# A change to a kernel

A Trainium2 kernel in raw Bass. Each change is traced through the code before it is run; then its result is given, and at the end why.

## The inputs

From the reference program:

~~~python
kernel_name = 'mk_seq_postln_d1_jaxref_r4_9fe9e4'
~~~

The reference program's inputs, by name, type and shape:

~~~text
L0_attn_X: float32 [8, 512, 256]
L0_attn_Wq: float32 [512, 256]
L0_attn_Wk: float32 [512, 256]
L0_attn_Wv: float32 [512, 256]
L0_attn_Wo: float32 [256, 512]
L0_attn_lq1: float32 [16, 16]
L0_attn_lk1: float32 [16, 16]
L0_attn_lq2: float32 [16, 16]
L0_attn_lk2: float32 [16, 16]
L0_attn_rms_scale: float32 [32]
L0_ffn_norm_gamma: float32 [256]
L0_ffn_slot_norm_gamma: float32 [256]
L0_ffn_slot_embeds: float32 [8, 128, 256]
L0_ffn_w1: float32 [8, 256, 1024]
L0_ffn_b1: float32 [8, 1024]
L0_ffn_w2: float32 [8, 1024, 256]
L0_ffn_b2: float32 [8, 256]
~~~

## The kernel

This version passes the check below. Parts that the changes do not touch are left out, as marked.

~~~python
import numpy as np
import concourse.bass as bass
from concourse import mybir
from contextlib import ExitStack
F32 = mybir.dt.float32
F32R = mybir.dt.float32r
ALU = mybir.AluOpType
ACT = mybir.ActivationFunctionType
AX = mybir.AxisListType
DBG = None
NB, N, D = 8, 512, 256
H, DH, DV = 16, 16, 32
E, S, HID = 8, 128, 1024
M = E * S
HD = H * DV
P = 128
NT, DC, HG = N // P, D // P, HD // P
STEPS = 2 * HG
HC = HID // P
LAMBDA_INIT = 0.8
EPS = 1e-5
NEG = -1e30
# ... lines 23 to 29 stand in the diff
    assert not any(queues.values()), queues
    return out
def phase1_schedules():
    def score(s):
        return [("A", s, u) for u in range(10)]
    def exponentials(s):
        return [("B", s, u) for u in range(5)]
    def values(s):
# ... lines 38 to 44 stand in the diff
        turn += woven(STEP_ORDER, {
            "p": values(s - 1), "B": exponentials(s), "a": score(s + 2) if s + 2 < STEPS else [],
            "T": [("T", s + 1, 0)], "S": [("SQ", s // 2 - 1, 0)] if s and s % 2 == 0 else []})
    last = STEPS - 1
# ... lines 49 to 60 stand in the diff
U_UNITS = [x for x in TURN if x[0] == "SL" or (x[0] in ("PVS", "PVV") and x[2] == NT - 1)]
NW, NS, NU = len(W_UNITS), len(S_UNITS), len(U_UNITS)
assert NW % 2 == 0 and NS % 2 == 0 and NU % 2 == 0
assert W_FIRST[-2:] == W_UNITS[-2:]
def w_reader(unit):
    return W_READER[unit[0]]
def u_reader(unit):
    return "act" if unit[0] == "SL" or unit[1] % 2 == 0 else "dve"
def read_by(units, reader, who, upto):
    return sum(reader(x) == who for x in units[:upto])
# ... lines 71 to 78 left out
def layer(nc, t, out, stop_after=3):
    ctx = ExitStack()
    with ctx:
# ... lines 82 to 84 left out
        def place(name, shape, dt, at):
            size = 4 * int(np.prod(shape[1:]))
            return nc.alloc_sbuf_tensor_at(name, shape, dt, offset=at), at + (size + 31) // 32 * 32
        def keep(name, shape, dt=F32):
            tensor, top[0] = place(name, shape, dt, top[0])
            return tensor
        ident = keep("ident", [P, P])
        powers = keep("powers", [P, 8])
        eps_col = keep("eps_col", [P, 1])
# ... lines 94 to 101 stand in the diff
        w_o = [keep(f"w_o{hl}", [P, HG, D], F32R) for hl in range(2)]
        sn_t = [keep(f"sn_t{hl}", [P, DC, M], F32R) for hl in range(2)]
        gamma = keep("gamma", [P, D])
        q_stack = keep("q_stack", [P, H, N], F32R)
        k_stack = keep("k_stack", [P, H, N], F32R)
        v_sb = keep("v_sb", [P, NT, HD])
        xn_t = [keep(f"xn_t{hl}", [P, DC, N], F32R) for hl in range(2)]
        x_raw = keep("x_raw", [P, DC, N])
        x_res = keep("x_res", [P, NT, D])
        m_col = keep("m_col", [P, STEPS, 16])
        m_row = keep("m_row", [16, 2, P], F32R)
        stat = keep("stat", [P, NT, 6])
# ... lines 114 to 120 stand in the diff
        x_t, stage, on, disp, e_c, xn = [], [], [], [], [], []
        for hl in range(2):
            tensor, at = place(f"x_t{hl}", [P, DC, N], F32R, at)
            x_t.append(tensor)
        for k in range(3):
            tensor, at = place(f"stage{k}", [P, 2, N], F32R, at)
            stage.append(tensor)
        for hl in range(2):
            tensor, at = place(f"on{hl}", [P, HG, N], F32R, at)
# ... lines 130 to 133 left out
            tensor, at = place(f"disp{hl}", [P, NT, M], F32R, at)
            disp.append(tensor)
        for k in range(2):
            tensor, at = place(f"e_c{k}", [P, M], F32, at)
            e_c.append(tensor)
        assert at <= top[0]
        r_at = top[0]
# ... lines 141 to 147 stand in the diff
            tensor, a3 = place(f"xn{hl}", [P, NT, D], F32R, a3)
            xn.append(tensor)
        ed_t, a3 = place("ed_t", [P, 4, N], F32, a3)
        assert max(a2, a3) <= nc.sbuf_usable_end, (max(a2, a3), nc.sbuf_usable_end)
        raw_at = p_at
        w_qk_raw, raw_at = place("w_qk_raw", [P, 2, DC, HD], F32, raw_at)
        w_v_raw, raw_at = place("w_v_raw", [P, DC, HD], F32, raw_at)
        w_o_raw, raw_at = place("w_o_raw", [P, HG, D], F32, raw_at)
        slot_raw, raw_at = place("slot_raw", [P, E, D], F32, raw_at)
        slot_n, raw_at = place("slot_n", [P, E, D], F32, raw_at)
        slot_gamma, raw_at = place("slot_gamma", [P, D], F32, raw_at)
        rms_col, raw_at = place("rms_col", [P, 1], F32, raw_at)
        lam_in, raw_at = place("lam_in", [P, 4, HG, DH], F32, raw_at)
# ... lines 161 to 164 left out
        qk_scr = nc.dram_tensor("qk_scr", [2, 2, HD, N], F32, **({"kind": DBG} if DBG else {})).ap()
# ... lines 166 to 170 left out
        def lo_part(eng, lo, src, hi):
            return eng.tensor_tensor(lo, src, hi.bitcast(F32), ALU.subtract)
# ... lines 173 to 181 left out
        with nc.Block() as block:
# ... lines 183 to 189 left out
            def _(dve):
                v = nc.vector
                n = [0]
                def link(ins):
                    n[0] += 1
                    ins.then_inc(pro_dve, 1)
                    dve.wait_ge(pro_dve, n[0])
# ... lines 197 to 223 left out
                for e in range(E):
                    ins = v.scalar_tensor_tensor(slot_n[:, e], slot_raw[:, e], small[:, 16 + e:17 + e],
# ... lines 226 to 233 left out
            def _(pool):
# ... lines 235 to 237 left out
                nc.gpsimd.memset(small[:, 40:48], 0.5).then_inc(pro_pool, 1)
# ... lines 239 to 243 left out
            def _(act):
                act.wait_ge(pro_dve, 4)
                nc.scalar.activation(lam_sum[:], lam_sum[:], ACT.Exp).then_inc(pro_act, 1)
                for k, (c, g) in enumerate(SN_UNITS):
                    act.wait_ge(pro_pe, k + 1)
                    nc.scalar.activation(sn_t[0][:, c, 512 * g:512 * g + 512], sn_bank(k), ACT.Copy)\
                        .then_inc(pro_act, 1)
            @block.tensor
            def _(pe):
                pe.wait_ge(pro_dve, slot_ready)
                for k, (c, g) in enumerate(SN_UNITS):
                    for e in range(4):
# ... lines 256 to 266 stand in the diff
        stage_out = [sem(f"stage_out{k}") for k in range(3)]
        m_row_in = [sem(f"m_row_in{k}") for k in range(2)]
        slots_out = [sem(f"slots_out{k}") for k in range(DC)]
        ec_out = [sem(f"ec_out{k}") for k in range(2)]
        STAGE_USES = [len(range(k, 8, 3)) for k in range(3)]
        stacks = (q_stack, k_stack)
        STACK_PARTS = ((0, 0, 1), (0, 1, 0))
        def ahead(i):
            return isinstance(i, int)
        def w_seq(i, kind, a, b=0):
            return (W_FIRST if ahead(i) else W_UNITS).index((kind, a, b))
        def s_seq(kind, a, b=0):
            return S_UNITS.index((kind, a, b))
        def u_seq(kind, a, b=NT - 1):
# ... lines 281 to 283 left out
        def w_unit(i, n):
            return w_bank(n if ahead(i) else n + len(W_FIRST))
# ... lines 286 to 289 left out
        def w_made(i, n):
            return w_ready, n + 1 if ahead(i) else len(W_FIRST) + i * NW + n + 1
# ... lines 292 to 298 left out
        def w_by_act(i, n):
            return w_by(i, n, "act", w_act, W_ACT)
        def w_reused(i, n):
            return n >= 2 or not ahead(i)
        def w_free(i, n):
            before = (W_FIRST if ahead(i) else W_UNITS)[n - 2]
            by = w_by_dve if w_reader(before) == "dve" else w_by_act
            return by(i, max(n - 1, 0))
        def u_by_dve(i, n):
            return u_dve, i * U_DVE + read_by(U_UNITS, u_reader, "dve", n) + START
        def u_by_act(i, n):
            return u_act, i * U_ACT + read_by(U_UNITS, u_reader, "act", n) + START
        def u_free(i, n):
            by = u_by_dve if u_reader(U_UNITS[n - 2]) == "dve" else u_by_act
            return by(i, max(n - 1, 0))
        def s_by_act(i, n):
# ... lines 315 to 320 stand in the diff
                mm = nc.tensor.matmul
                def products(out, pairs):
                    for k, (stationary, moving) in enumerate(pairs):
                        last = mm(out, stationary, moving, start=k == 0, stop=k == len(pairs) - 1)
                    return last
                def turn(i, schedule):
                    for kind, a, b in schedule:
                        if kind == "QK":
                            qk, hg = a // HG, a % HG
                            if a == 0:
                                pe.wait_ge(xt_split, 2 * (i + 1) + 2)
                            n = w_seq(i, kind, a)
                            if w_reused(i, n):
                                pe.wait_ge(*w_free(i, n))
                            products(w_unit(i, n), [
                                (w_qk[x][:, qk, c, P * hg:P * hg + P], x_t[y][:, c, :])
                                for c in range(DC) for x, y in PARTS]).then_inc(w_ready, 1)
                        elif kind == "VP":
                            n = w_seq(i, kind, a)
                            if w_reused(i, n):
                                pe.wait_ge(*w_free(i, n))
                            products(w_unit(i, n), [
                                (x_t[x][:, c, P * a:P * a + P], w_v[y][:, c, :])
# ... lines 344 to 350 stand in the diff
                            r, hg = 64 * (a % 2), a // 2
                            for h, qt, col in A_PIECES[b]:
                                keys = P * (qt + 1)
                                last = mm(w_unit(i, n)[:, col:col + keys],
                                          q_stack[r:r + 49, 4 * hg + h, P * qt:P * qt + P],
                                          k_stack[r:r + 49, 4 * hg + h, 0:keys], start=True, stop=True)
                            last.then_inc(w_ready, 1)
                        elif kind == "T":
                            n = w_seq(i, kind, a)
                            if w_reused(i, n):
                                pe.wait_ge(*w_free(i, n))
                            pe.wait_ge(*w_by_dve(i, 0 if a == 1 else w_seq(i, "A", a, 9) + 1))
                            nc.tensor.transpose(w_unit(i, n)[0:16, 0:P], m_col[:, a, :], ident[:])\
                                .then_inc(w_ready, 1)
                        elif kind == "B":
# ... lines 366 to 369 left out
                            r, hg = 64 * (a % 2), a // 2
# ... lines 371 to 378 left out
                            last.then_inc(s_ready, 1)
                        elif kind in ("PVS", "PVV"):
                            n = u_seq(kind, a, NT - 1)
                            if b == 0:
                                pe.wait_ge(masked, i * 5 * STEPS + 5 * (a + 1))
                                pe.wait_ge(*u_free(i, n))
                            hg = a // 2
                            for h in range(4):
                                unit, col = p_piece(h, b)
                                q0 = P * b
                                stationary = (ones[:] if kind == "PVS" else
                                              v_sb[:, b, DV * (4 * hg + h):DV * (4 * hg + h) + DV])
                                last = mm(u_bank(n)[DV * h:DV * h + DV, q0:N], stationary,
                                          p_sb[a % 2][:, unit, col:col + N - q0],
                                          start=b == 0, stop=b == NT - 1, skip_group_check=True)
                            if b == NT - 1:
                                last.then_inc(u_ready, 1)
                        elif kind == "MS":
# ... lines 397 to 421 stand in the diff
                            if w_reused(i, n):
                                pe.wait_ge(*w_free(i, n))
                            if a == 0:
                                pe.wait_ge(on_ready, i * HG + HG)
                            for k in range(2):
                                qt = 2 * a + k
                                last = products(w_unit(i, n)[:, D * k:D * k + D], [
                                    (on[x][:, hg, P * qt:P * qt + P], w_o[y][:, hg, :])
                                    for hg in range(HG) for x, y in PARTS])
                            last.then_inc(w_ready, 1)
                        elif kind == "XNT":
                            n = w_seq(i, kind, a)
                            if w_reused(i, n):
                                pe.wait_ge(*w_free(i, n))
                            pe.wait_ge(xn_ready, 2 * i + 1)
# ... lines 437 to 439 left out
                            last.then_inc(w_ready, 1)
                        elif kind == "L2":
                            n = s_seq(kind, a)
                            pe.wait_ge(*s_free(i, n))
                            if a == 0:
                                pe.wait_ge(*w_by_dve(i, w_seq(i, "XNT", 1) + 1))
# ... lines 446 to 450 left out
                            last.then_inc(s_ready, 1)
                        elif kind == "L1":
# ... lines 453 to 458 left out
                            last.then_inc(s_ready, 1)
                        elif kind == "TD":
                            n = w_seq(i, kind, a)
                            if w_reused(i, n):
                                pe.wait_ge(*w_free(i, n))
# ... lines 464 to 467 left out
                            last.then_inc(w_ready, 1)
                        elif kind == "SL":
                            n = u_seq(kind, a, b)
                            pe.wait_ge(*u_free(i, n))
                            if b == 0:
                                pe.wait_ge(*w_by_dve(i, w_seq(i, "TD", 4 * a + 3) + 1))
                            if (a, b) == (0, 0):
                                pe.wait_ge(xn_ready, 2 * i + 2)
                            products(u_bank(n), [
                                (xn[x][:, k, P * b:P * b + P], disp[y][:, k, 512 * a:512 * a + 512])
                                for k in range(NT) for x, y in PARTS]).then_inc(u_ready, 1)
# ... lines 479 to 482 left out
            def _(sp):
                def turn(i, schedule):
                    for kind, a, b in schedule:
                        if kind == "XL":
                            if not ahead(i):
                                sp.wait_ge(xt_split, 2 * (i + 1))
                                sp.nop(nofuse=True)
                            sp.dma_start(x_raw[:], t["x_t"][bass.ds(i + 1, 1)].rearrange(
                                "o (c p) n -> p (o c) n", p=P)).then_inc(xt_in, 16)
                            if not ahead(i):
                                sp.dma_start(x_res[:], t["x"][bass.ds(i, 1)].rearrange(
# ... lines 494 to 514 stand in the diff
                            r = 64 * (a % 2) + 49
                            sp.dma_start(q_stack[r:r + 1, 4 * (a // 2):4 * (a // 2) + 4, :].bitcast(F32)
                                         .rearrange("p h (k n) -> p (h k) n", n=P),
                                         m_row[:, a % 2, :].bitcast(F32)).then_inc(m_row_in[a % 2], 16)
                        elif kind == "XNT" and a == 0:
                            sp.wait_ge(x_ready, i + 1)
                            sp.nop(nofuse=True)
                            sp.dma_start(x_scr[bass.ds(i, 1)].rearrange("o p k d -> p (o k) d"), x_res[:])\
                                .then_inc(x_out, 16)
                        elif kind == "SL":
                            sp.wait_ge(*u_by_act(i, u_seq(kind, a, b) + 1))
                            sp.nop(nofuse=True)
# ... lines 527 to 537 left out
                    sp.wait_ge(xn_ready, 2 * i + 2)
# ... lines 539 to 542 left out
                    for k in range(2):
                        sp.wait_ge(ec_out[k], 32 * i + 32)
                        sp.nop(nofuse=True)
                    sp.wait_ge(x_out, 16 * i + 16)
                    sp.nop(nofuse=True)
                turn(-1, FIRST)
                with sp.Fori(0, NB) as i:
                    turn(i, TURN)
                sp.wait_ge(m_row_in[0], 64 * NB + 16)
            @block.scalar
            def _(act):
                ac = nc.scalar.activation
                def turn(i, schedule):
                    for kind, a, b in schedule:
# ... lines 557 to 567 stand in the diff
                        elif kind == "T":
                            act.wait_ge(*w_made(i, n))
                            ac(m_row[:, a % 2, :], w_unit(i, n)[0:16, 0:P], ACT.Copy).then_inc(w_act, 1)
                        elif kind == "B":
                            n = s_seq(kind, a, b)
                            if b == 0 and a >= 2:
                                act.wait_ge(u_ready, i * NU + 2 * (a - 1))
                            act.wait_ge(s_ready, i * NS + n + 1)
                            ac(p_sb[a % 2][:, b, :], s_unit(n).rearrange("p k n -> p (k n)"), ACT.Exp,
                               scale=float(DH) ** -0.5).then_inc(s_done, 1)
                        elif kind in ("PVS", "PVV") and a % 2 == 0 and b == NT - 1:
                            n = u_seq(kind, a)
                            if kind == "PVS":
                                act.wait_ge(o_squared, i * HG + a // 2 + START)
                            act.wait_ge(u_ready, i * NU + n + 1)
                            ac(o_tmp[:, 0 if kind == "PVS" else 1, :], u_bank(n), ACT.Copy)\
                                .then_inc(u_act, 1)
                        elif kind == "SQ":
                            act.wait_ge(o_ready, i * HG + a + 1)
                            ac(o_sq[:, a, :], o_sq[:, a, :], ACT.Square, scale=EPS ** 0.5)
# ... lines 588 to 597 stand in the diff
                        elif kind == "L2":
                            n = s_seq(kind, a)
                            act.wait_ge(gneg_ready, i * 4 + a + 1)
                            for k in range(2):
                                mt = 2 * a + k
                                if mt >= 4:
                                    act.wait_ge(w_ready, i * NW + w_seq(i, "TD", mt - 4) + 1)
                                last = ac(ed_t[:, mt % 4, :], s_unit(n)[:, k, :], ACT.Exp,
                                          bias=small[:, 16 + mt:17 + mt],
                                          accum_out=small[:, 24 + mt:25 + mt])
                            last.then_inc(s_done, 1)
                        elif kind == "L1":
# ... lines 610 to 613 left out
                            ac(e_c[a % 2][:], s_unit(n).rearrange("p k n -> p (k n)"), ACT.Exp,
                               bias=small[:, 44 + a:45 + a],
                               accum_out=small[:, 48 + a:49 + a]).then_inc(s_done, 1)
                        elif kind == "TD":
                            if a == 0:
                                for k in range(3):
                                    act.wait_ge(stage_out[k], 16 * (i + 2) * STAGE_USES[k])
                            act.wait_ge(*w_made(i, n))
                            ac(disp[0][:, :, P * a:P * a + P], w_unit(i, n).rearrange("p (k m) -> p k m", m=P),
                               ACT.Copy).then_inc(td_hi, 1)
                        elif kind == "SL":
# ... lines 625 to 627 left out
                            act.wait_ge(u_ready, i * NU + n + 1)
                            ac(slots[:, b, :], u_bank(n), ACT.Copy).then_inc(u_act, 1)
# ... lines 630 to 635 left out
            def _(pool):
                g = nc.gpsimd
                def turn(i, schedule):
                    for kind, a, b in schedule:
                        if kind == "B":
                            pool.wait_ge(*s_by_act(i, s_seq(kind, a, b) + 1))
# ... lines 642 to 653 left out
                        elif kind == "SQ":
                            pool.wait_ge(squares, i * HG + a + 1)
                            g.tensor_tensor(o_sq[:, a, :], o_sq[:, a, :], o_tmp[:, 1, :], ALU.add)\
                                .then_inc(o_squared, 1)
                        elif kind == "WO" and a == 1:
# ... lines 659 to 663 left out
                            g.tensor_tensor(small[:, 4:8], small[:, 0:4], powers[:, 0:4], ALU.pow)\
                                .then_inc(rstd_ready, 1)
                            pool.wait_ge(sq_ready, i + 1)
                            g.tensor_tensor(small[:, 56:60], sumsq[:], powers[:, 4:8], ALU.pow)\
                                .then_inc(norm_ready, 1)
# ... lines 669 to 673 left out
            def _(dve):
                v = nc.vector
                LINKS = 24
                def turn(i, schedule):
                    n_links = [0]
                    def link(ins):
                        n_links[0] += 1
                        ins.then_inc(chain_d, 1)
                        dve.wait_ge(chain_d, i * LINKS + n_links[0])
                    for kind, a, b in schedule:
                        if kind in W_READER:
                            n = w_seq(i, kind, a, b)
                        if kind == "XS":
                            if not ahead(i):
                                dve.wait_ge(u_ready, i * NU + u_seq("PVV", STEPS - 2) + 1)
                            dve.wait_ge(xt_in, 16 * (i + 1) + 16)
                            v.tensor_copy(x_t[0][:], x_raw[:]).then_inc(xt_split, 1)
# ... lines 691 to 698 stand in the diff
                            dve.nop(nofuse=True)
                            for h, qt, col in A_PIECES[b]:
                                keys = P * (qt + 1)
                                last = v.tensor_tensor_reduce(
                                    out=w_unit(i, n)[:, col:col + keys], in0=w_unit(i, n)[:, col:col + keys],
                                    in1=mask_a[:, N - keys:N], scale=1.0, scalar=-3e38, op0=ALU.add,
                                    op1=ALU.max, accum_out=m_col[:, a, 4 * h + qt:4 * h + qt + 1])
                            last.then_inc(w_dve, 1)
                        elif kind == "PVS" and a % 2 and b == NT - 1:
                            n = u_seq(kind, a)
                            dve.wait_ge(*u_by_act(i, n))
                            dve.wait_ge(u_ready, i * NU + n + 1)
                            v.tensor_tensor(o_sq[:, a // 2, :], o_tmp[:, 0, :], u_bank(n), ALU.mult)
                            v.tensor_tensor(o_tmp[:, 1, :], o_tmp[:, 1, :], u_bank(n), ALU.mult)\
                                .then_inc(u_dve, 1)
                        elif kind == "PVV" and a % 2 and b == NT - 1:
                            n, hg = u_seq(kind, a), a // 2
                            dve.wait_ge(*u_by_dve(i, n))
                            dve.wait_ge(u_ready, i * NU + n + 1)
                            v.scalar_tensor_tensor(o_tmp[:, 0, :], u_bank(n), neg_lam[:, hg:hg + 1],
                                                   o_tmp[:, 0, :], ALU.mult, ALU.mult).then_inc(u_dve, 1)
                            dve.wait_ge(*u_by_dve(i, n + 1))
                            v.tensor_tensor(o_sb[:, hg, :], o_tmp[:, 0, :], o_tmp[:, 1, :], ALU.add)\
# ... lines 722 to 728 stand in the diff
                                .then_inc(w_dve, 1)
                            dve.wait_ge(*w_by_dve(i, n + 1))
                            link(v.tensor_copy(on[0][:, a, :], o_sb[:, a, :]))
                            lo_part(v, on[1][:, a, :], o_sb[:, a, :], on[0][:, a, :]).then_inc(on_ready, 1)
                        elif kind == "WO":
                            if a == 0:
                                dve.wait_ge(xres_in, 16 * i + 16)
                            dve.wait_ge(*w_made(i, n))
                            x2 = x_res[:, 2 * a:2 * a + 2, :]
                            v.tensor_tensor(x2, x2, w_unit(i, n).rearrange("p (k d) -> p k d", d=D), ALU.add)\
                                .then_inc(w_dve, 1)
                            dve.wait_ge(*w_by_dve(i, n + 1))
                            for k in range(2 * a, 2 * a + 2):
                                last = v.bn_stats(stat[:, k, :], x_res[:, k, :])
                            if a == 1:
                                link(last)
                                dve.nop(nofuse=True)
# ... lines 746 to 774 stand in the diff
                        elif kind == "L2":
                            n = s_seq(kind, a)
                            dve.wait_ge(s_ready, i * NS + n + 1)
                            link(v.reduce_max(small[:, 8 + 2 * a:10 + 2 * a], s_unit(n), AX.X))
                            v.tensor_scalar(small[:, 16 + 2 * a:18 + 2 * a], small[:, 8 + 2 * a:10 + 2 * a],
                                            -1.0, None, ALU.mult).then_inc(gneg_ready, 1)
                            dve.wait_ge(*s_by_act(i, n + 1))
                            link(v.reciprocal(small[:, 32 + 2 * a:34 + 2 * a],
                                              small[:, 24 + 2 * a:26 + 2 * a]))
                            for mt in (2 * a, 2 * a + 1):
                                v.tensor_scalar(ed_t[:, mt % 4, :], ed_t[:, mt % 4, :],
                                                small[:, 32 + mt:33 + mt], None, ALU.mult)\
                                    .then_inc(ed_ready, 1)
                        elif kind == "L1":
                            n = s_seq(kind, a)
                            dve.wait_ge(s_ready, i * NS + n + 1)
                            link(v.reduce_max(small[:, 40 + a:41 + a],
                                              s_unit(n).rearrange("p k n -> p (k n)"), AX.X))
                            v.tensor_scalar(small[:, 44 + a:45 + a], small[:, 40 + a:41 + a],
                                            -1.0, None, ALU.mult).then_inc(cneg_ready, 1)
                            dve.wait_ge(*s_by_act(i, n + 1))
                            link(v.reciprocal(small[:, 52 + a:53 + a], small[:, 48 + a:49 + a]))
                            v.tensor_scalar(e_c[a % 2][:], e_c[a % 2][:], small[:, 52 + a:53 + a], None,
                                            ALU.mult).then_inc(ec_ready, 1)
                        elif kind == "TD":
                            hi, lo = (disp[hl][:, :, P * a:P * a + P] for hl in range(2))
                            dve.wait_ge(td_hi, i * E + a + 1)
                            lo_part(v, lo, w_unit(i, n).rearrange("p (k m) -> p k m", m=P), hi)\
                                .then_inc(w_dve, 1)
                    assert ahead(i) or n_links[0] == LINKS, n_links[0]
                dve.sem_inc(u_dve, START)
# ... lines 806 to 853 left out
        with nc.Block() as block:
# ... lines 855 to 878 left out
            def _(pool):
                for k in range(2):
                    pool.dma_start(start_scr[k], ident[0:16, 0:16]).then_inc(eo_out[k], 16 * START)
# ... lines 882 to 892 left out
            def _(pe):
                mm = nc.tensor.matmul
# ... lines 895 to 940 left out
            def _(dve):
                v = nc.vector
                def split_raw(expert, k, q):
# ... lines 944 to 947 left out
                    lo_part(v, parts[k][1][:], raw[:], parts[k][0][:]).then_inc(raw_split, 1)
                def turn(i, more):
                    for kind, k, hf, u in PAIR_ORDER:
# ... lines 951 to 953 left out
                        elif kind == "H":
# ... lines 955 to 960 left out
                            lo_part(v, lo, src, hi).then_inc(h_split, 1)
# ... lines 962 to 1017 left out
        with nc.Block() as block:
# ... lines 1019 to 1061 left out
            def _(pe):
                mm = nc.tensor.matmul
# ... lines 1064 to 1087 left out
            def _(act):
                def work(batch, k, pair, order):
                    for kind, ahead_by, u in order:
                        b, kb, pb = batch + 1, 1 - k, pair + k
                        if kind == "ES":
                            act.wait_ge(eo_loaded[kb], 16 * pb + 16)
                            nc.scalar.activation(eo_p[kb][0][:], eo_in[kb][:], ACT.Copy).then_inc(eo_hi, 1)
# ... lines 1095 to 1100 left out
            def _(dve):
# ... lines 1102 to 1104 left out
                def work(batch, k, pair, order):
                    for kind, ahead_by, u in order:
                        b, kb, pb = batch + 1, 1 - k, pair + k
                        if kind == "ES":
                            dve.wait_ge(eo_hi, b + 1)
                            lo_part(v, eo_p[kb][1][:], eo_in[kb][:], eo_p[kb][0][:]).then_inc(eo_split, 1)
# ... lines 1111 to 1114 left out
                        elif kind == "Y":
# ... lines 1116 to 1119 left out
                            v.tensor_tensor(x, x, u_bank(u)[:, 0:D], ALU.add).then_inc(y_done, 1)
# ... lines 1121 to 1137 left out
def layouts(L0_attn_X, L0_attn_Wq, L0_attn_Wk, L0_attn_Wv, L0_attn_Wo, L0_attn_lq1, L0_attn_lk1,
# ... lines 1139 to 1143 left out
        return np.repeat(x.reshape(HG, 4, DH).transpose(1, 0, 2), DV, axis=0)
    rows = np.arange(P)
    arrays = {
        "x": L0_attn_X,
        "x_t": L0_attn_X.transpose(0, 2, 1)[list(range(NB)) + [0]],
        "w_qk": np.stack([tiled(L0_attn_Wq.T), tiled(L0_attn_Wk.T)], axis=1),
        "w_v": tiled(L0_attn_Wv.T), "w_o": tiled(L0_attn_Wo.T),
        "lam_in": np.stack([per_head(x) for x in (L0_attn_lq1, L0_attn_lq2, L0_attn_lk1, L0_attn_lk2)], 1),
        "rms_col": np.tile(L0_attn_rms_scale, 4)[:, None],
        "gamma": np.broadcast_to(L0_ffn_norm_gamma, (P, D)),
        "slot_gamma": np.broadcast_to(L0_ffn_slot_norm_gamma, (P, D)),
        "slot": L0_ffn_slot_embeds.transpose(1, 0, 2),
        "w1": L0_ffn_w1, "w2": L0_ffn_w2,
# ... lines 1157 to 1164 stand in the diff
    return {k: np.ascontiguousarray(v) for k, v in arrays.items()}
def kernel(**inputs):
    import concourse.bacc as bacc
    from concourse.bass_utils import run_bass_kernel_spmd
    nc = bacc.Bacc("TRN2", target_bir_lowering=False, num_devices=1)
    arrays = layouts(**{k: np.asarray(v) for k, v in inputs.items()})
    t = {k: nc.dram_tensor("in_" + k, v.shape, F32, kind="ExternalInput").ap() for k, v in arrays.items()}
    out = nc.dram_tensor("out", (NB, N, D), F32, kind="ExternalOutput").ap()
# ... lines 1173 to 1175 left out
~~~

## The check

Each version is built for the chip and then run in the instruction-level simulator with its race detector on. The run must end, and the outputs must be finite and agree with the reference within bounds. A version can fail by a data race, a semaphore race, a deadlock, NaN or inf, wrong values, a read of memory that it has not written, or a refusal by the build. The simulator fills memory that was never written with NaN and refuses most reads of bytes that still belong to an earlier tile.

## Change 1, to the kernel above

~~~diff
--- before.py
+++ after.py
@@ -23,7 +23,8 @@
 START = 1
 PARTS = ((0, 0), (0, 1), (1, 0))
 STEP_ORDER = "aBaBaapaBBTapBaSapapaapppp"
-LAST_ORDER = "pppppppBpXqqBqBBBppppppppqSqmqmmqmqmmvvwwvxx21v2DD2DD2fffDfsfDff1sf1DfffDfffffsfff1sfffff"
+LAST_ORDER = "pppppppBpXqqBqBBBppppppppqSqmqmqqmmmvmwwnvfffnfvfnxxf21v2DD2DD2fffDfsfDff1sf1DfffDfffffsfff1sfffff"
+QK_ORDER = [k for hg in range(HG) for k in (hg, HG + hg)]
 def woven(order, queues):
     queues = {letter: list(units) for letter, units in queues.items()}
     out = [queues[letter].pop(0) for letter in order if queues[letter]]
@@ -38,7 +39,7 @@
         return [(kind, s, j) for kind in ("PVS", "PVV") for j in range(NT)] if s >= 0 else []
     def units(kind, count):
         return [(kind, k, 0) for k in range(count)]
-    x_split, projections, v_units = [("XS", 0, 0)], units("QK", 2 * HG), units("VP", NT)
+    x_split, projections, v_units = [("XS", 0, 0)], [("QK", k, 0) for k in QK_ORDER], units("VP", NT)
     first = [("XL", 0, 0)] + x_split + projections + v_units + score(0) + score(1) + [("T", 0, 0)]
     turn = [("XL", 0, 0)]
     for s in range(STEPS - 1):
@@ -49,12 +50,12 @@
     turn += woven(LAST_ORDER, {
         "p": values(last - 1) + values(last), "B": exponentials(last), "S": [("SQ", HG - 1, 0)],
         "X": x_split, "q": projections, "v": v_units, "f": score(0) + score(1),
-        "m": units("MS", 1) + units("MT", 1) + units("MB", HG), "w": units("WO", 2),
+        "m": units("MS", 2) + units("MB", HG), "n": units("LN", 3), "w": units("WO", 2),
         "x": units("XNT", DC), "2": units("L2", 4), "1": units("L1", NT), "D": units("TD", E),
         "s": [("SL", a, b) for a in range(2) for b in range(DC)]})
     return first, turn + [("T", 0, 0)]
 FIRST, TURN = phase1_schedules()
-W_READER = {"QK": "dve", "VP": "act", "A": "dve", "T": "act", "MS": "act", "MT": "act", "MB": "dve",
+W_READER = {"QK": "dve", "VP": "act", "A": "dve", "T": "act", "MS": "act", "MB": "dve",
             "WO": "dve", "XNT": "dve", "TD": "dve"}
 W_FIRST, W_UNITS = ([x for x in units if x[0] in W_READER] for units in (FIRST, TURN))
 S_UNITS = [x for x in TURN if x[0] in ("B", "L2", "L1")]
@@ -94,8 +95,8 @@
         base = top[0]
         ones = keep("ones", [P, DV])
         mask_a = keep("mask_a", [P, N])
-        head_mean = keep("head_mean", [P, 4])
-        head_rows = keep("head_rows", [16, HG, P])
+        head_mean = keep("head_mean", [P, DV])
+        head_rows = keep("head_rows", [P, P])
         neg_lam = keep("neg_lam", [P, HG])
         w_qk = [keep(f"w_qk{hl}", [P, 2, DC, HD], F32R) for hl in range(2)]
         w_v = [keep(f"w_v{hl}", [P, DC, HD], F32R) for hl in range(2)]
@@ -114,7 +115,6 @@
         aggr = keep("aggr", [P, NT, 2])
         small = keep("small", [P, 64])
         sumsq = keep("sumsq", [P, NT])
-        r_rms = keep("r_rms", [P, NT * H])
         p_at = top[0]
         p_sb = [keep(f"p_sb{k}", [P, 5, 1024]) for k in range(2)]
         at = p_at
@@ -141,7 +141,6 @@
         o_sb, a2 = place("o_sb", [P, HG, N], F32, r_at)
         o_tmp, a2 = place("o_tmp", [P, 2, N], F32, a2)
         o_sq, a2 = place("o_sq", [P, HG, N], F32, a2)
-        r_row = nc.alloc_sbuf_tensor_at("r_row", [16, N], F32, offset=r_at + 4 * HG * N)
         xn_f, a3 = place("xn_f", [P, NT, D], F32, r_at)
         slots = nc.alloc_sbuf_tensor_at("slots", [P, DC, 512], F32, offset=r_at)
         for hl in range(2):
@@ -256,11 +255,11 @@
                         last = nc.tensor.transpose(sn_bank(k)[:, P * e:P * e + P],
                                                    slot_n[:, 4 * g + e, P * c:P * c + P], ident[:])
                     last.then_inc(pro_pe, 1)
-        (w_ready, w_dve, w_act, s_ready, s_done, u_ready, u_dve, u_act, xt_in, xt_split, qk_hi, stack_in,
+        (w_ready, w_dve, w_act, s_ready, s_done, u_ready, u_dve, u_act, xt_in, xt_split, qk_hi, stack_first, stack_rest,
          xres_in, masked, o_ready, squares, o_squared, r_ready, on_ready, stats_ready, rstd_ready, x_ready,
          sq_ready, norm_ready, xn_ready, xnt_hi, gneg_ready, ed_ready, td_hi, cneg_ready,
          ec_ready, x_out, chain_d, chain_p) = (sem(x) for x in (
-             "w_ready w_dve w_act s_ready s_done u_ready u_dve u_act xt_in xt_split qk_hi stack_in "
+             "w_ready w_dve w_act s_ready s_done u_ready u_dve u_act xt_in xt_split qk_hi stack_first stack_rest "
              "xres_in masked o_ready squares o_squared r_ready on_ready stats_ready rstd_ready x_ready "
              "sq_ready norm_ready xn_ready xnt_hi gneg_ready ed_ready td_hi cneg_ready "
              "ec_ready x_out chain_d chain_p").split())
@@ -315,6 +314,7 @@
             return s_done, i * NS + n + START
         def s_free(i, n):
             return s_by_act(i, max(n - 1, 0))
+        r_rms = o_sq[:, 0, :]
         with nc.Block() as block:
             @block.tensor
             def _(pe):
@@ -344,7 +344,9 @@
                                 for c in range(DC) for x, y in PARTS]).then_inc(w_ready, 1)
                         elif kind == "A":
                             if (a, b) == (0, 0):
-                                pe.wait_ge(stack_in, 192 * (i + 1) + 192)
+                                pe.wait_ge(stack_first, 192 * (i + 1) + 192)
+                            if (a, b) == (2, 0):
+                                pe.wait_ge(stack_rest, 192 * i + 192)
                             n = w_seq(i, kind, a, b)
                             if w_reused(i, n):
                                 pe.wait_ge(*w_free(i, n))
@@ -397,25 +399,17 @@
                             n = w_seq(i, kind, a)
                             pe.wait_ge(*w_free(i, n))
                             pe.wait_ge(o_squared, i * HG + HG + START)
-                            for k in range(NT):
-                                for hg in range(HG):
-                                    col = H * k + 4 * hg
-                                    last = mm(w_unit(i, n)[:, col:col + 4], o_sq[:, hg, P * k:P * k + P],
-                                              head_mean[:], start=True, stop=True)
-                            last.then_inc(w_ready, 1)
-                        elif kind == "MT":
-                            n = w_seq(i, kind, a)
-                            pe.wait_ge(*w_free(i, n))
-                            pe.wait_ge(r_ready, i + 1)
-                            for k in range(NT):
-                                last = nc.tensor.transpose(w_unit(i, n)[0:H, P * k:P * k + P],
-                                                           r_rms[:, H * k:H * k + H], ident[:])
+                            for hg in range(HG):
+                                last = mm(w_unit(i, n)[DV * hg:DV * hg + DV, 0:N // 2], head_mean[:],
+                                          o_sq[:, hg, N // 2 * a:N // 2 * a + N // 2],
+                                          start=True, stop=True, skip_group_check=True)
                             last.then_inc(w_ready, 1)
                         elif kind == "MB":
                             n = w_seq(i, kind, a)
                             pe.wait_ge(*w_free(i, n))
-                            pe.wait_ge(*w_by_act(i, w_seq(i, "MT", 0) + 1))
-                            mm(w_unit(i, n), head_rows[:, a, :], r_row[:], start=True, stop=True)\
+                            pe.wait_ge(r_ready, 2 * i + 2)
+                            rows = slice(DV * a, DV * a + DV)
+                            mm(w_unit(i, n), head_rows[rows, :], r_rms[rows, :], start=True, stop=True)\
                                 .then_inc(w_ready, 1)
                         elif kind == "WO":
                             n = w_seq(i, kind, a)
@@ -494,21 +488,24 @@
                                     "o (k p) d -> p (o k) d", p=P)).then_inc(xres_in, 16)
                         elif kind == "QK":
                             sp.wait_ge(*w_by_dve(i, w_seq(i, kind, a) + 1))
-                            qk, hg = a // HG, a % HG
+                            qk, hg, pos = a // HG, a % HG, QK_ORDER.index(a)
                             sp.dma_start(qk_scr[qk, :, P * hg:P * hg + P, :].rearrange("l p n -> p l n"),
-                                         stage[a % 3][:].bitcast(F32)).then_inc(stage_out[a % 3], 16)
-                            if a % HG == HG - 1:
-                                for k in range(3):
+                                         stage[pos % 3][:].bitcast(F32)).then_inc(stage_out[pos % 3], 16)
+                            if pos in (1, 7):
+                                for k in range(min(3, pos + 1)):
                                     sp.wait_ge(stage_out[k], 16 * ((i + 1) * STAGE_USES[k]
-                                                                   + len(range(k, a + 1, 3))))
+                                                                   + len(range(k, pos + 1, 3))))
                                 if not ahead(i):
-                                    sp.wait_ge(s_ready, i * NS + s_seq("B", STEPS - 1, 4) + 1)
-                                view = qk_scr[qk].rearrange("l (h m r) n -> l m r h n", m=2, r=DH)
-                                for m in range(2):
-                                    for k, part in enumerate(STACK_PARTS[qk]):
-                                        r = 64 * m + DH * k
-                                        sp.dma_start(stacks[qk][r:r + DH, :, :].bitcast(F32),
-                                                     view[part, m]).then_inc(stack_in, 16)
+                                    sp.wait_ge(s_ready, i * NS + s_seq("B", 1 if pos == 1 else 7, 4) + 1)
+                                loaded, g0, g1 = (stack_first, 0, 1) if pos == 1 else (stack_rest, 1, HG)
+                                for q in range(2):
+                                    view = qk_scr[q].rearrange("l (h m r) n -> l m r h n", m=2, r=DH)
+                                    for m in range(2):
+                                        for k, part in enumerate(STACK_PARTS[q]):
+                                            r = 64 * m + DH * k
+                                            sp.dma_start(
+                                                stacks[q][r:r + DH, 4 * g0:4 * g1, :].bitcast(F32),
+                                                view[part, m, :, 4 * g0:4 * g1]).then_inc(loaded, 16)
                         elif kind == "T":
                             n = w_seq(i, kind, a)
                             sp.wait_ge(*w_by_act(i, n + 1))
@@ -557,11 +554,12 @@
                         if kind in W_READER:
                             n = w_seq(i, kind, a, b)
                         if kind == "QK":
-                            if a >= 3:
-                                act.wait_ge(stage_out[a % 3],
-                                            16 * ((i + 1) * STAGE_USES[a % 3] + a // 3))
+                            pos = QK_ORDER.index(a)
+                            if pos >= 3:
+                                act.wait_ge(stage_out[pos % 3],
+                                            16 * ((i + 1) * STAGE_USES[pos % 3] + pos // 3))
                             act.wait_ge(*w_made(i, n))
-                            ac(stage[a % 3][:, 0, :], w_unit(i, n), ACT.Copy).then_inc(qk_hi, 1)
+                            ac(stage[pos % 3][:, 0, :], w_unit(i, n), ACT.Copy).then_inc(qk_hi, 1)
                         elif kind == "VP":
                             act.wait_ge(*w_made(i, n))
                             ac(v_sb[:, a, :], w_unit(i, n), ACT.Copy).then_inc(w_act, 1)
@@ -588,10 +586,10 @@
                             ac(o_tmp[:, 1, :], o_sb[:, a, :], ACT.Square).then_inc(squares, 1)
                         elif kind == "MS":
                             act.wait_ge(*w_made(i, n))
-                            ac(r_rms[:], w_unit(i, n)[:, 0:NT * H], ACT.Sqrt).then_inc(w_act, 1)
-                        elif kind == "MT":
-                            act.wait_ge(*w_made(i, n))
-                            ac(r_row[:], w_unit(i, n)[0:H, :], ACT.Copy).then_inc(w_act, 1)
+                            if a == 0:
+                                act.wait_ge(*w_made(i, w_seq(i, kind, 1)))
+                            ac(r_rms[:, N // 2 * a:N // 2 * a + N // 2], w_unit(i, n)[:, 0:N // 2],
+                               ACT.Sqrt).then_inc(w_act, 1)
                         elif kind == "XNT":
                             act.wait_ge(*w_made(i, n))
                             ac(xn_t[0][:, a, :], w_unit(i, n), ACT.Copy).then_inc(xnt_hi, 1)
@@ -691,8 +689,9 @@
                             dve.wait_ge(xt_split, 2 * (i + 1) + 1)
                             lo_part(v, x_t[1][:], x_raw[:], x_t[0][:]).then_inc(xt_split, 1)
                         elif kind == "QK":
-                            dve.wait_ge(qk_hi, 8 * (i + 1) + a + 1)
-                            lo_part(v, stage[a % 3][:, 1, :], w_unit(i, n), stage[a % 3][:, 0, :])\
+                            pos = QK_ORDER.index(a)
+                            dve.wait_ge(qk_hi, 8 * (i + 1) + pos + 1)
+                            lo_part(v, stage[pos % 3][:, 1, :], w_unit(i, n), stage[pos % 3][:, 0, :])\
                                 .then_inc(w_dve, 1)
                         elif kind == "A":
                             dve.wait_ge(*w_made(i, n))
@@ -722,7 +721,8 @@
                                 .then_inc(o_ready, 1)
                         elif kind == "MS":
                             dve.wait_ge(*w_by_act(i, n + 1))
-                            v.reciprocal(r_rms[:], r_rms[:]).then_inc(r_ready, 1)
+                            half = r_rms[:, N // 2 * a:N // 2 * a + N // 2]
+                            v.reciprocal(half, half).then_inc(r_ready, 1)
                         elif kind == "MB":
                             dve.wait_ge(*w_made(i, n))
                             v.tensor_tensor(o_sb[:, a, :], o_sb[:, a, :], w_unit(i, n), ALU.mult)\
@@ -746,29 +746,32 @@
                                 for k in range(NT):
                                     last = v.bn_aggr(aggr[:, k, :], stat[:, k, :])
                                 last.then_inc(stats_ready, 1)
-                                dve.wait_ge(rstd_ready, i + 1)
-                                for k in range(NT):
-                                    last = v.tensor_scalar(x_res[:, k, :], x_res[:, k, :], aggr[:, k, 0:1],
-                                                           small[:, 4 + k:5 + k], ALU.subtract, ALU.mult)
-                                last.then_inc(x_ready, 1)
-                                dve.wait_ge(x_ready, i + 1)
-                                for k in range(NT):
-                                    last = v.tensor_tensor_reduce(
-                                        out=xn_f[:, k, :], in0=x_res[:, k, :], in1=x_res[:, k, :], scale=1.0,
-                                        scalar=0.0, op0=ALU.mult, op1=ALU.add, accum_out=sumsq[:, k:k + 1])
-                                last.then_inc(sq_ready, 1)
-                                dve.wait_ge(norm_ready, i + 1)
-                                link(v.tensor_scalar(small[:, 56:60], small[:, 56:60], 1e-12,
-                                                     float(D) ** -0.5, ALU.max, ALU.mult))
-                                link(v.reciprocal(small[:, 0:4], small[:, 56:60]))
-                                for k in range(NT):
-                                    last = v.scalar_tensor_tensor(xn_f[:, k, :], x_res[:, k, :],
-                                                                  small[:, k:k + 1], gamma[:],
-                                                                  ALU.mult, ALU.mult)
-                                last.then_inc(xn_ready, 1)
-                                dve.wait_ge(xn_ready, 2 * i + 1)
-                                link(v.tensor_copy(xn[0][:], xn_f[:]))
-                                lo_part(v, xn[1][:], xn_f[:], xn[0][:]).then_inc(xn_ready, 1)
+                        elif kind == "LN" and a == 0:
+                            dve.wait_ge(rstd_ready, i + 1)
+                            for k in range(NT):
+                                last = v.tensor_scalar(x_res[:, k, :], x_res[:, k, :], aggr[:, k, 0:1],
+                                                       small[:, 4 + k:5 + k], ALU.subtract, ALU.mult)
+                            last.then_inc(x_ready, 1)
+                            dve.wait_ge(x_ready, i + 1)
+                            for k in range(NT):
+                                last = v.tensor_tensor_reduce(
+                                    out=xn_f[:, k, :], in0=x_res[:, k, :], in1=x_res[:, k, :], scale=1.0,
+                                    scalar=0.0, op0=ALU.mult, op1=ALU.add, accum_out=sumsq[:, k:k + 1])
+                            last.then_inc(sq_ready, 1)
+                        elif kind == "LN" and a == 1:
+                            dve.wait_ge(norm_ready, i + 1)
+                            link(v.tensor_scalar(small[:, 56:60], small[:, 56:60], 1e-12,
+                                                 float(D) ** -0.5, ALU.max, ALU.mult))
+                            link(v.reciprocal(small[:, 0:4], small[:, 56:60]))
+                            for k in range(NT):
+                                last = v.scalar_tensor_tensor(xn_f[:, k, :], x_res[:, k, :],
+                                                              small[:, k:k + 1], gamma[:],
+                                                              ALU.mult, ALU.mult)
+                            last.then_inc(xn_ready, 1)
+                        elif kind == "LN":
+                            dve.wait_ge(xn_ready, 2 * i + 1)
+                            link(v.tensor_copy(xn[0][:], xn_f[:]))
+                            lo_part(v, xn[1][:], xn_f[:], xn[0][:]).then_inc(xn_ready, 1)
                         elif kind == "XNT":
                             dve.wait_ge(xnt_hi, 2 * i + a + 1)
                             lo_part(v, xn_t[1][:, a, :], w_unit(i, n), xn_t[0][:, a, :]).then_inc(w_dve, 1)
@@ -1157,8 +1160,9 @@
         "b1": L0_ffn_b1.reshape(E, HC, P).transpose(0, 2, 1),
         "b2": np.broadcast_to(L0_ffn_b2[:, None, :], (E, P, D)),
         "ident": np.eye(P, dtype=np.float32),
-        "head_mean": np.kron(np.eye(4), np.full((DV, 1), 1 / DV)).astype(np.float32),
-        "head_rows": np.kron(np.eye(H), np.ones((1, DV))).reshape(H, HG, P).astype(np.float32),
+        "head_mean": np.kron(np.eye(4), np.full((DV, DV // 4), 1 / DV)).astype(np.float32),
+        "head_rows": np.tile(np.kron(np.eye(4), np.eye(DV // 4, 1) @ np.ones((1, DV))), (HG, 1))
+        .astype(np.float32),
         "mask_a": np.concatenate([np.zeros((P, N - P)), np.where(rows[None] > rows[:, None], NEG, 0.0)],
                                  axis=1).astype(np.float32),
     }
~~~

### Trace

1. Hunks in order.
- LAST_ORDER rewritten and QK_ORDER added. Projections now run 0,4,1,5,2,6,3,7.
- Units: MS becomes two, MT goes, LN (three) is new. W_READER drops MT.
- head_mean becomes [P,32] and head_rows [P,P]. The r_rms and r_row tensors go. r_rms becomes o_sq[:,0,:].
- stack_in splits into stack_first and stack_rest.
- PE: A waits, MS products, MB operands and wait. SP: QK stage index and stack loads in two parts.
- Act: QK stage index; MS Sqrt by half with an extra wait. DVE: QK index, MS reciprocal by half, LN split out of WO.
- layouts(): new contents for head_mean and head_rows.

2. Does the order string drain all the queues, as `assert not any(queues.values())` demands? HG = 512/128 = 4, STEPS = 8. Needed: p 16, B 5, S 1, X 1, q 8, v 4, f 20, m 2+4 = 6, n 3, w 2, x 2, "2" 4, "1" 4, D 8, s 4. The string has p 7+1+8 = 16; B 1+1+3 = 5; q 2+1+1+1+1+2 = 8; m 1+1+3+1 = 6; v 4; w 2; n 3; x 2; D 2+2+1+1+1+1 = 8; "1" 4; "2" 4; s 4. f exceeds 20, and the surplus is skipped by `if queues[letter]`. The assert holds.

3. Parities. W units per turn: QK 8, VP 4, A 60+20 = 80, T 8, MS 2, MB 4, WO 2, XNT 2, TD 8 = 118, even. The S units are 40+4+4 = 48, even. The last W units are A(1,9) then T(0): f's twentieth comes after D8, and only s and "1" follow, so `W_FIRST[-2:] == W_UNITS[-2:]` is met.

4. LINKS = 24 on DVE: MB 4, WO a=1 one, LN a=1 two, LN a=2 one, L2 8, L1 8. The sum is 24, as before.

5. New matmul operands. MS: head_mean [128,32] against o_sq [128,256], output at partitions 32*hg, four column tiles of one bank, the same form as the PVS outputs. MB: stationary head_rows[32a:32a+32, :] and moving r_rms[32a:32a+32, :] start on the same partition, with K = 32. head_rows is kron(eye 4, [8,32]) = [32,128], tiled four times to [128,128]. Row 8h is one over columns 32h..32h+31, and MS puts head h's mean in rows 8h..8h+7. The shapes and values agree.

6. Stack counters. Per load: 2 (q) × 2 (m) × 3 (parts) = 12 DMAs, ×16 = 192. A(0,0) in turn i is the next batch's and waits for 192(i+1)+192; FIRST with i = -1 gives 192. A(2,0) waits for `192 * i + 192` on stack_rest, which at i = 0 is FIRST's load. Both match. Overwriting heads 0..3 waits for B(1,4), the last reader of hg 0 (steps 0 and 1). The rest waits for B(7,4).

7. Stage buffers. Uses by pos: k=0 is 0,3,6; k=1 is 1,4,7; k=2 is 2,5, so STAGE_USES is 3,3,2. Act waits `(i+1)*STAGE_USES + pos // 3`; for pos 3 in FIRST that is 16, the first store of stage 0. SP at pos 7 waits for 3,3,2 stores. Nothing is lost here.

8. Now the PE's MS units. Where do MS0 and MS1 sit among the W units? The string segment is `qSqmqmqqmmmvm`. SQ is not a W unit. The W order there is QK (fifth), MS0, QK (sixth), MS1, QK, QK, MB0, ... Call MS0's index n; QK (pos 5) is n+1; MS1 is n+2.

9. PE at MS1: `pe.wait_ge(*w_free(i, n))`. w_free takes `before = W_UNITS[n - 2]`, here index (n+2)-2 = n, which is MS0. Its W_READER is "act", so the wait is w_by_act(i, n+1), the count of act-read units among indices 0..n, MS0 included. The body of w_by is left out, but its arguments name w_act and the unit count; its siblings u_by_act and u_by_dve use read_by over the first n units.

10. What raises w_act for MS0? Only `ac(r_rms[...], w_unit(i, n)[:, 0:N // 2], ACT.Sqrt).then_inc(w_act, 1)` with a = 0. Before it Act executes `act.wait_ge(*w_made(i, n))` and then `act.wait_ge(*w_made(i, w_seq(i, kind, 1)))`. The second is w_ready >= len(W_FIRST) + i*118 + (n+2) + 1.

11. Can w_ready reach that without MS1? Every W unit increments w_ready once, in PE program order. At the point where PE stands before MS1, the count is len(W_FIRST) + i*118 + n + 2, one short. PE cannot go on until w_act counts MS0, and Act cannot count MS0 until w_ready counts MS1. Could another Act unit raise w_act instead? The Act waits stand in its own program order, so VP and T units later in the order lie behind the blocked MS0; those earlier are already in the count. `dve.sem_inc(u_dve, START)` style offsets touch other semaphores. The cycle closes in the first trip, i = 0.

12. Might the banks or the order avoid it? w_free is written with n - 2 whatever w_bank does, and only adjacent MS units (MS1 at n+1) would escape. The unit between them is QK pos 5, which is in W_READER. The old schedule had a single MS with no look-ahead wait, so the cycle is new.

13. Remaining places. r_rms over o_sq[:,0,:]: Sqrt of half 0 waits for both MS products, so PE's reads of o_sq are over before the write, and that order is the purpose of the new wait. MB waits for r_ready 2i+2, both reciprocals. LN 0 to 2 keep the waits rstd_ready, x_ready, norm_ready and xn_ready of the old block. SBUF use falls for head_rows (2048 to 512 bytes per partition) and r_rms, and rises by 112 for head_mean.

14. Weighing. No build-time assert on the schedule fails, and the loads and operands are consistent. The PE and Act cycle at MS0 and MS1 is certain on every schedule and is met in batch 0, before any output. The forecast is that the run stops in a deadlock.

Verdict before the run: it deadlocks (chance of passing: 3 in 100).

### Result

The version deadlocked.

~~~text
DeadlockException: Deadlock detected!
simulate(): machine quiescent with 7 timeline(s) still parked — deadlock:
  Core 0: ACT waits for PE, PE waits for ACT.
  The program has branches, so an instruction said to be still to come may never run.
  Core 0: ACT is stuck at I-2539 (Activation, kernel.py:591): w_ready (Sem105) is 107 and must be >= 108. PE I-397 (Matmult, kernel.py:356) adds 1 on each pass of its loop, and PE is stuck in that loop at I-1391; 117 more instructions would add to it.
  Core 0: PE is stuck at I-1391 (EventSemaphore, just before kernel.py:403): w_act (Sem107) is 12 and must be >= 13. ACT I-2262 (Activation, kernel.py:568) adds 1 on each pass of its loop, and ACT is stuck in that loop at I-2539; 13 more instructions would add to it.
  Core 0: SP is stuck at I-2054 (DMACopy, kernel.py:492): w_dve (Sem106) is 93 and must be >= 94. DVE I-6706 (ISA, kernel.py:701) adds 1 on each pass of its loop, and DVE is stuck in that loop at I-3531; 103 more instructions would add to it.
  Core 0: DVE is stuck at I-3531 (Reciprocal, kernel.py:725): w_act (Sem107) is 12 and must be >= 13. ACT I-2262 (Activation, kernel.py:568) adds 1 on each pass of its loop, and ACT is stuck in that loop at I-2539; 13 more instructions would add to it.
  Core 0: PL is stuck at I-2959 (EventSemaphore, just before kernel.py:659): stats_ready (Sem125) is 0 and must be >= 1. DVE I-3630 (BNStatsAggregate, kernel.py:747) would add 1, but comes 49 instructions after I-3531, where DVE is stuck.
~~~

## Trying a fix

Steps 9 to 11 found it: ACT lacks w_ready 108 (MS1), PE lacks w_act 13 (MS0). Repair: adjacent MS units, step 12's escape, keeping both waits. As a precaution: nothing awaits the last stack_rest loads on their own semaphore, so SP also waits for 192 * NB + 192.

~~~diff
--- before.py
+++ after.py
@@ -24,5 +24,5 @@
 PARTS = ((0, 0), (0, 1), (1, 0))
 STEP_ORDER = "aBaBaapaBBTapBaSapapaapppp"
-LAST_ORDER = "pppppppBpXqqBqBBBppppppppqSqmqmqqmmmvmwwnvfffnfvfnxxf21v2DD2DD2fffDfsfDff1sf1DfffDfffffsfff1sfffff"
+LAST_ORDER = "pppppppBpXqqBqBBBppppppppqSqqmmqqmmmvmwwnvfffnfvfnxxf21v2DD2DD2fffDfsfDff1sf1DfffDfffffsfff1sfffff"
 QK_ORDER = [k for hg in range(HG) for k in (hg, HG + hg)]
 def woven(order, queues):
@@ -546,4 +546,5 @@
                 with sp.Fori(0, NB) as i:
                     turn(i, TURN)
+                sp.wait_ge(stack_rest, 192 * NB + 192)
                 sp.wait_ge(m_row_in[0], 64 * NB + 16)
             @block.scalar
~~~

PE's MS1 now waits only for DVE's read of QK position 5, which ACT serves before MS0; both products can then be made. Unit counts and parities stay. The last stack_rest loads are complete before SP leaves the block; nine groups of 192 meet the count. The risk is a race in the new operand placement or the stack loads that the deadlock hid, though the printed orderings look sound. Chance of passing: 86 in 100.

The patched version passed the check.

The run confirms that the reorder cures the cycle; the patched version was not run on a chip. Given up is the QK between MS0 and MS1. The kept ACT wait orders more than the disjoint columns need. The forecast's "waits only for DVE's read" is false: MS1 also waits on `o_squared`. "nothing awaits the last stack_rest loads" guesses at left-out lines; no run tested that added SP wait alone.

## Why change 1 failed

A wait never ends when its increment lies behind another wait that only the waiter's later work can meet; the code and the message both show this here. Before the change there was a single MS, so ACT waited only for the unit that it was about to read. The unit two places later still had to wait for that bank, but ACT did not wait for that unit before its Sqrt of MS. A chip would hang too, since the Trainium skill's page "Debugging Trainium Hangs" names unsatisfiable semaphore waits as a usual cause (not run).

The trace in hindsight. The forecast was right, and steps 8 to 11 decided it. One side figure is false: step 13 says that head_mean adds 112 bytes per partition, but `place` rounds each size up to 32 bytes, so it grows from 32 to 128, by 96. Nothing rests on it. Recounted, the 118 W units, 24 links and 192 per stack load hold. Step 9 rested on the left-out body of `w_by`; the message's count of w_act settles it. Step 12's escape by adjacent units is what the patched version uses, and it passed. Step 13's "the purpose of the new wait" is a guess: the first Sqrt writes columns 0 to 255 of o_sq, while MS1 reads columns 256 to 511.

To carry over. When a reader of a rotating bank gains a wait for a later unit, check whether the producer, at that unit or at one before it, must first wait for the bank that this same reader is holding; count the units between them in the schedule string.
